# Two-layer transformer decoder with cross attention, routed experts and a feed-forward block

A Trainium2 kernel in raw Bass, and a series of changes to it. Each change is traced through the code, then its result is given.

The kernel runs four phases in turn on each engine: layer 0's self and cross attention, a routed expert block with 8 experts, layer 1's attention, and a mixture feed-forward that stores `out`. The tensor engine fills PSUM banks such as `score_ps`, `flip_ps`, `value_ps` and `job_ps`, and the scalar and vector engines read them back into SBUF. The attention is a software pipeline of units of four heads, in which a slot scores one unit, flips the unit from two slots before and forms values for the unit from three slots before. In the expert block, `turn` transposes an expert's rows, `up` and `down` are its two products, and most buffers alternate by the expert's parity `par`. Counting semaphores, written out by hand, order every buffer between engines and between instructions of one engine.

## The inputs

The reference program's inputs, by name, type and shape:

~~~text
x: float32 [8, 128, 128]
ctx_1024: float32 [8, 77, 128]
L0_attn_Wq: float32 [128, 128]
L0_attn_bq: float32 [128]
L0_attn_Wk: float32 [128, 128]
L0_attn_bk: float32 [128]
L0_attn_Wv: float32 [128, 128]
L0_attn_bv: float32 [128]
L0_attn_Wr: float32 [128, 512]
L0_attn_br: float32 [512]
L0_attn_Wo: float32 [128, 128]
L0_attn_bo: float32 [128]
L0_xattn_Wq: float32 [128, 1024]
L0_xattn_Wk: float32 [128, 1024]
L0_xattn_Wv: float32 [128, 1024]
L0_xattn_Wk_ip: float32 [128, 1024]
L0_xattn_Wv_ip: float32 [128, 1024]
L0_xattn_Wo: float32 [1024, 128]
L0_xattn_bo: float32 [128]
L0_ffn_Wr: float32 [128, 8]
L0_ffn_W1: float32 [8, 128, 512]
L0_ffn_W2: float32 [8, 512, 128]
L1_attn_w_in: float32 [384, 128]
L1_attn_b_in: float32 [384]
L1_attn_w_out: float32 [128, 128]
L1_attn_b_out: float32 [128]
L1_xattn_Wq: float32 [128, 1024]
L1_xattn_Wkv: float32 [128, 2048]
L1_xattn_Wo: float32 [1024, 128]
L1_xattn_g_in: float32 [128]
L1_xattn_g_out: float32 [128]
L1_xattn_null_kv: float32 [2, 64]
L1_ffn_gate_w: float32 [16, 128]
L1_ffn_w_gate: float32 [16, 128, 64]
L1_ffn_w_up: float32 [16, 128, 64]
L1_ffn_w_down: float32 [16, 64, 128]
L1_ffn_ws_gate: float32 [128, 64]
L1_ffn_ws_up: float32 [128, 64]
L1_ffn_ws_down: float32 [64, 128]
~~~

## The kernel

This version passes the check below. Parts that the changes do not touch are left out, as marked.

~~~python
from contextlib import ExitStack, nullcontext
import numpy as np
import concourse.bass as bass
from concourse import mybir
F32 = mybir.dt.float32
BF16 = mybir.dt.bfloat16
U32 = mybir.dt.uint32
ALU = mybir.AluOpType
ACT = mybir.ActivationFunctionType
AX_X = mybir.AxisListType.X
P = 128
BATCHES = 8
TOKENS = 128
D = 128
HEADS = 16
GROUP = 4
GROUPS = HEADS // GROUP
CTX = 77
XD = 64
VD = 8
LN_EPS = 1e-5
BANK = 512
EXPERTS = 8
CAP = int(1.25 * BATCHES * TOKENS / EXPERTS)
SLOTS = EXPERTS * CAP
HALF = CAP // 2
FB = 4
E2 = 16
M2 = 64
ROUTE_SCALE = 2.5
LAYERS = (
# ... lines 32 to 34 left out
X_SCALE = XD ** -0.5
# ... lines 36 to 41 left out
def attn_columns(layer):
    n = LAYERS[layer]["blocks"]
    return columns(("wq", n * P), ("wk", n * P), ("wv", D), ("wo", D), ("bv", D), ("bo", D), ("bq", n), ("bk", n))
X_COLS = columns(("wq", 1024), ("wk", 1024), ("wv", 1024), ("wo", 1024), ("row", D), ("col", 1), ("null", 1))
GU = E2 * M2 + M2
F_COLS = columns(("wg", E2 * M2), ("wu", E2 * M2), ("ws", 2 * M2), ("wd", 9 * D), ("gate", E2))
C_COLS = columns(("ident", P), ("rev8", BATCHES * EXPERTS), ("rev16", E2), ("token", BATCHES), ("wr", EXPERTS),
                 ("tri", P))
class Unit:
    def __init__(self, kind, batch, group, b, c):
        self.kind, self.batch, self.group, self.b, self.c = kind, batch, group, b, c
        self.par = c % 2
    def count(self, back=0):
        return self.b * 8 + (self.c + 1 - back)
    def half(self):
        return self.b * 4 + (self.c // 2 + 1)
CREDIT = 2
def turns(layer, u, back=0):
    if not LAYERS[layer]["own_values"]:
        return u.count(back)
    return u.batch * GROUPS + (u.group + 1 + CREDIT - back)
# ... lines 63 to 66 left out
def has_turned(layer, u):
    return LAYERS[layer]["own_values"] or not isinstance(u.b, int) or u.c >= 2
# ... lines 69 to 72 left out
class Job:
    def __init__(self, name, batch, b=0, c=0, per=0, before=None):
        self.name, self.batch, self.b, self.c, self.per, self.before = name, batch, b, c, per, before
        self.par = c % 2
    def count(self):
        return self.b * self.per + (self.c + 1)
# ... lines 79 to 92 left out
def after_loop(layer):
    qa, ka, qx, kx, vx, tx = job_names(layer)
    return [[(n, 6) for n in vx], [], [], [("ta", 7), ("ya", 7)] + [(n, 7) for n in kx] + [("xx", 7)] + [(n, 7) for n in qx],
            [], [], [(n, 7) for n in vx] + [(n, 6) for n in tx], [("yx", 6)],
            [], [], [(n, 7) for n in tx] + [("yx", 7)]]
PER_LOOP = [sum(map(len, in_loop(layer))) for layer in range(2)]
LOOPS = BATCHES - 2
def numbered(layer, slots, first, b, before):
    out, made = [], list(before)
    for slot in slots:
        out.append([])
        for name, k in slot:
            made.append(Job(name, b + k, b, first + len(made) - 2, PER_LOOP[layer], made[-2]))
            out[-1].append(made[-1])
    return out
def slots_before(layer):
    units = [Unit("a", k, g, 0, 4 * k + g) for k in range(2) for g in range(GROUPS)]
    jobs = numbered(layer, before_loop(layer), 0, 0, [None, None])
    return [(None, None, None, jobs[0])] + [
        (u, units[i - 2] if i >= 2 else None, units[i - 3] if i >= 3 else None, jobs[i + 1])
        for i, u in enumerate(units)]
def slots_loop(layer, b):
    first = sum(map(len, before_loop(layer)))
    units = [Unit("a", b + 1, g, b, 4 + g) for g in range(1, GROUPS)]
    units += [Unit("x", b, g, b, 8 + g) for g in range(GROUPS)] + [Unit("a", b + 2, g, b, 12 + g) for g in range(GROUPS)]
    return [(units[i + 3], units[i + 1], units[i], jobs) for i, jobs in enumerate(numbered(layer, in_loop(layer), first, b, [Job("qx0", b), Job("qx1", b)]))]
def slots_after(layer):
    first = sum(map(len, before_loop(layer))) + LOOPS * PER_LOOP[layer]
    n = 8 * (BATCHES - 1)
    units = [Unit("a", 7, g, 0, n - 4 + g) for g in range(1, GROUPS)]
    units += [Unit("x", 6 + k, g, 0, n + 4 * k + g) for k in range(2) for g in range(GROUPS)] + [None] * 3
    return [(units[i + 3], units[i + 1], units[i], jobs) for i, jobs in enumerate(numbered(layer, after_loop(layer), first, 0, [Job("qx0", 6), Job("qx1", 6)]))]
def decoder(nc, x, ctx_t, consts, attn, cross, null_v, w1, w2, ffn, out):
    stack = ExitStack()
    with stack:
        def sb(name, shape, dt=F32):
            return stack.enter_context(nc.sbuf_tensor(name, shape, dt))
        def sem(name):
            return stack.enter_context(nc.semaphore(name))
        const_sb = sb("const_sb", [P, C_COLS[1]])
        attn_sb = [sb(f"attn_sb{n}", [P, attn_columns(n)[1]]) for n in range(2)]
        cross_sb = [sb(f"cross_sb{n}", [P, X_COLS[1]]) for n in range(2)]
        ffn_sb = sb("ffn_sb", [P, F_COLS[1]])
        def cut(tensor, table, name):
            a, b = table[0][name]
            return tensor[:, a:b]
        ident = cut(const_sb, C_COLS, "ident")
        def wa(layer, name):
            return cut(attn_sb[layer], attn_columns(layer), name)
        def wx(layer, name):
            return cut(cross_sb[layer], X_COLS, name)
        xres = sb("xres", [P, BATCHES, D])
        cur_a = sb("cur_a", [P, D])
        cur_x = sb("cur_x", [P, D])
        ctx_cur = sb("ctx_cur", [P, CTX])
        xt_a = sb("xt_a", [P, TOKENS])
        xt_x = sb("xt_x", [P, TOKENS])
# ... lines 150 to 152 left out
        q_x = sb("q_x", [P, 8, TOKENS])
        k_x = sb("k_x", [P, 8, CTX + 1])
        v_x = sb("v_x", [CTX + 1, HEADS, XD + 1])
        negmax = sb("negmax", [P, 2, GROUP])
# ... lines 157 to 204 left out
        slots_dram = nc.dram_tensor("slots_dram", (SLOTS + BATCHES * TOKENS, D), F32).ap()
        outs_dram = nc.dram_tensor("outs_dram", (SLOTS, D), F32).ap()
# ... lines 207 to 220 left out
        bank = [stack.enter_context(nc.psum_tensor(f"bank{i}", [P, BANK], F32)) for i in range(8)]
# ... lines 222 to 245 left out
            def __init__(self, prefix, *names):
                for name in names:
                    self.__dict__[name] = sem(f"{prefix}_{name}")
# ... lines 249 to 254 left out
        def hold(eng, semaphore, value):
            eng.wait_ge(semaphore, value)
            eng.sem_inc(held, 1)
        def mm(out_ap, lhs, rhs, first=True, last=True):
            return nc.tensor.matmul(out_ap, lhs, rhs, start=first, stop=last)
        def static(v):
            return isinstance(v, int)
        def mixes(layer, u):
            return u.kind == "x" or not LAYERS[layer]["own_values"]
        def pe_unit_scores(pe, layer, s, u):
            cfg = LAYERS[layer]
            if u.group == 0:
                n = cfg["blocks"] // 4 if u.kind == "a" else 2
                pe.wait_ge(s.q_a if u.kind == "a" else s.q_x, (u.batch + 1) * n)
                pe.wait_ge(s.k_a if u.kind == "a" else s.k_x, (u.batch + 1) * n)
            if not static(u.b) or u.c >= 2:
                pe.wait_ge(s.probs, u.count(2))
# ... lines 272 to 281 left out
        def pe_unit_flip(pe, layer, s, u):
# ... lines 283 to 286 left out
            for i in range(GROUP):
                last = nc.tensor.transpose(flip_ps[u.par][0:keys, i * P:(i + 1) * P], probs[:, u.par, i, 0:keys], ident)
            last.then_inc(s.flipped, 1)
        def pe_unit_values(pe, layer, s, u):
            keys, v, w = (TOKENS, v_a, VD + 1) if u.kind == "a" else (LAYERS[layer]["keys"], v_x, XD + 1)
# ... lines 292 to 308 left out
        def pe_job(pe, layer, s, j):
# ... lines 310 to 345 left out
            elif name == "ta":
                if cfg["own_values"]:
                    pe.wait_ge(s.mixed, k + 1)
                else:
                    pe.wait_ge(s.divided, 8 * k + 4 if static(k) and k == 0 else 8 * k)
                last = nc.tensor.transpose(ps[:, 0:P], mix_a[:, :, :].rearrange("p h d -> p (h d)"), ident)
            elif name[0:2] == "tx":
                if cfg["own_values"]:
                    pe.wait_ge(s.divided, k * GROUPS + (GROUPS + CREDIT))
                else:
                    pe.wait_ge(s.divided, 8 * k + 12 if not static(k) or k < 7 else 64)
                n = int(name[2])
                flat = mix_x[:, :, :].rearrange("p h d -> p (h d)")
# ... lines 359 to 368 left out
            last.then_inc(s.job, 1)
        def pe_slot(pe, layer, s, scored, flipped, valued, jobs):
            if scored:
                pe_unit_scores(pe, layer, s, scored)
# ... lines 373 to 376 left out
            for j in jobs:
                pe_job(pe, layer, s, j)
        def pe_layer(pe, layer):
            s = sig[layer]
            pe.wait_ge(in_const, 16)
            pe.wait_ge(in_attn[layer], 16)
            if LAYERS[layer]["own_values"]:
                for semaphore in (s.flipped, s.values):
                    pe.sem_inc(semaphore, CREDIT)
            for slot in slots_before(layer):
                pe_slot(pe, layer, s, *slot)
            with pe.Fori(0, LOOPS) as b:
                for slot in slots_loop(layer, b):
                    pe_slot(pe, layer, s, *slot)
            for slot in slots_after(layer):
                pe_slot(pe, layer, s, *slot)
        def pe_experts(pe):
# ... lines 394 to 402 left out
            pe.wait_ge(moe.onehot, 1)
            cum = value_ps[1][:, 0:BATCHES * EXPERTS].rearrange("p (b e) -> p b e", b=BATCHES)
            mm(cum, tri_b[:], onehot_b[:, :, :], True, False)
            for i in range(BATCHES - 1):
                n = BATCHES - 1 - i
                last = mm(cum[:, i + 1:BATCHES, :], ones_b[:], onehot_b[:, i:i + 1, :].to_broadcast([P, n, EXPERTS]),
                          False, i == BATCHES - 2)
            last.then_inc(moe.cum, 1)
            def turn(e, par):
                pe.wait_ge(moe.slot_in1 if par else moe.slot_in0, e * 8 + (2 - par) * 8)
                for t in range(2):
                    last = nc.tensor.transpose(job_ps[par][:, t * HALF:(t + 1) * HALF], slot_in[:, par, t, :],
                                               ident[0:HALF, 0:HALF])
                last.then_inc(moe.flipped, 1)
            def up(e, par):
                pe.wait_ge(moe.slot_t, e + 1)
                pe.wait_ge(moe.w_in1 if par else moe.w_in0, e * 16 + (2 - par) * 16)
                if not static(e) or e > 0:
                    pe.wait_ge(moe.relu_s, e)
                    pe.wait_ge(moe.relu_v, e)
                for fb in range(FB):
                    last = mm(score_ps[fb // 2][:, (fb % 2) * CAP:(fb % 2 + 1) * CAP], w1_sb[:, par, fb * P:(fb + 1) * P],
                              slot_t[:, par, :])
                    if fb % 2:
                        last.then_inc(moe.up, 1)
            def down(e, par):
                pe.wait_ge(moe.relu_s, e + 1)
                pe.wait_ge(moe.relu_v, e + 1)
                if not static(e) or e > 1:
                    pe.wait_ge(moe.out_sb, e - 1)
                for t in range(2):
                    for fb in range(FB):
                        last = mm(value_ps[par][0:HALF, t * D:(t + 1) * D], hidden[:, fb, t * HALF:(t + 1) * HALF],
                                  w2_sb[:, par, fb, :], fb == 0, fb == FB - 1)
                last.then_inc(moe.down, 1)
            turn(0, 0)
            up(0, 0)
            turn(1, 1)
            down(0, 0)
            up(1, 1)
            turn(2, 0)
            down(1, 1)
            with pe.Fori(1, EXPERTS // 2 - 1) as i:
                up(i * 2, 0)
                turn(i * 2 + 1, 1)
                down(i * 2, 0)
                up(i * 2 + 1, 1)
                turn(i * 2 + 2, 0)
                down(i * 2 + 1, 1)
            up(EXPERTS - 2, 0)
            turn(EXPERTS - 1, 1)
            down(EXPERTS - 2, 0)
            up(EXPERTS - 1, 1)
            down(EXPERTS - 1, 1)
        def pe_ffn(pe):
            pe.wait_ge(in_ffn, 16)
            gate_w, ws = cut(ffn_sb, F_COLS, "gate"), cut(ffn_sb, F_COLS, "ws")
            wg, wu, wd = (cut(ffn_sb, F_COLS, n) for n in ("wg", "wu", "wd"))
            def turn(k):
                pe.wait_ge(f.cur, k + 1)
                if not static(k) or k > 0:
                    pe.wait_ge(f.gate_sb, k)
                nc.tensor.transpose(job_ps[0][:, 0:P], cur_a[:], ident).then_inc(f.turned, 1)
            def up(k):
                pe.wait_ge(f.xt, k + 1)
                mm(job_ps[0][:, 0:E2], xt_f[:], gate_w)
                mm(job_ps[0][:, E2:E2 + 2 * M2], xt_f[:], ws).then_inc(f.gate, 1)
                for c in range(2):
                    if not static(k) or k > 0:
                        pe.wait_ge(f.hid, k * 2 - 1 + c)
                    mm(up_ps[c][0][:, :], xt_f[:], wg[:, c * BANK:(c + 1) * BANK])
                    mm(up_ps[c][1][:, :], xt_f[:], wu[:, c * BANK:(c + 1) * BANK]).then_inc(f.up0 if c == 0 else f.up1, 1)
            def down(k):
                if not static(k) or k > 0:
                    pe.wait_ge(f.y, k)
                hold(pe, f.hid_s, k + 1)
                nc.tensor.transpose(job_ps[1][0:M2, D:D + P], hid_s2[:], ident).then_inc(f.flip_s, 1)
                for c in range(2):
                    pe.wait_ge(f.routed, k * 2 + (1 + c))
                    for i in range(4):
                        last = nc.tensor.transpose(value_ps[c][:, i * P:(i + 1) * P], hid_r[:, c, i * P:(i + 1) * P], ident)
                    last.then_inc(f.flip0 if c == 0 else f.flip1, 1)
                pe.wait_ge(f.ht_s, k + 1)
                mm(job_ps[1][:, 0:D], ht_s[:], wd[0:M2, 8 * D:9 * D], True, False)
                for i in range(8):
                    if i % 4 == 0:
                        pe.wait_ge(f.ht1 if i else f.ht0, k + 1)
                    last = mm(job_ps[1][:, 0:D], ht[:, i, :], wd[:, i * D:(i + 1) * D], False, i == 7)
                last.then_inc(f.down, 1)
            turn(0)
            up(0)
            turn(1)
            with pe.Fori(1, BATCHES - 1) as k:
                up(k)
                turn(k + 1)
                down(k - 1)
            up(BATCHES - 1)
            down(BATCHES - 2)
            down(BATCHES - 1)
        def act_unit_exp(act, layer, s, u):
# ... lines 503 to 507 left out
            elif has_turned(layer, u):
                act.wait_ge(s.flipped, turns(layer, u, 2))
            for i in range(GROUP):
                last = nc.scalar.activation(to[:, u.par, i, 0:keys], score_ps[u.par][:, i * P:i * P + keys], ACT.Exp,
                                            bias=negmax[:, u.par, i:i + 1])
            last.then_inc(s.probs, 1)
        def act_unit_flip_out(act, layer, s, u):
            keys = TOKENS if u.kind == "a" else LAYERS[layer]["keys"]
            act.wait_ge(s.flipped, turns(layer, u))
            if has_turned(layer, u):
                act.wait_ge(s.values, turns(layer, u, 2))
            nc.scalar.copy(probs_t[0:keys, u.par, :, :],
                           flip_ps[u.par][0:keys, :].rearrange("p (h t) -> p h t", h=GROUP)).then_inc(s.flip_out_s, 1)
        def act_job(act, layer, s, j):
# ... lines 522 to 543 left out
            else:
                n = int(name[2])
                done = nc.scalar.mul(k_x[:, 4 * n:4 * n + 4, 0:CTX], blocks[:, :, 0:CTX], X_SCALE), s.k_x
            done[0].then_inc(done[1], 1)
        def act_slot(act, layer, s, scored, flipped, valued, jobs):
            if scored:
                act_unit_exp(act, layer, s, scored)
            if flipped and flipped.par == 1 and mixes(layer, flipped):
                act_unit_flip_out(act, layer, s, flipped)
            for j in jobs:
                act_job(act, layer, s, j)
        def act_layer(act, layer):
            s = sig[layer]
            act.wait_ge(ready_kb, layer + 1)
            if LAYERS[layer]["own_values"]:
                act.sem_inc(s.flip_out_s, CREDIT // 2)
            for slot in slots_before(layer):
                act_slot(act, layer, s, *slot)
            with act.Fori(0, LOOPS) as b:
                for slot in slots_loop(layer, b):
                    act_slot(act, layer, s, *slot)
            for slot in slots_after(layer):
                act_slot(act, layer, s, *slot)
        def act_experts(act):
            for i in range(2):
                act.wait_ge(moe.turned1 if i else moe.turned0, 1)
                nc.scalar.copy(x2t[:, 4 * i:4 * i + 4, :], flip_ps[i][:, :].rearrange("p (b t) -> p b t", b=4)).then_inc(moe.x2t, 1)
            act.wait_ge(moe.centred, 1)
            nc.scalar.activation(lg["exp"][:], lg["centred"][:], ACT.Exp).then_inc(moe.exp, 1)
            def one(e, par):
                act.wait_ge(moe.flipped, e + 1)
                nc.scalar.copy(slot_t[:, par, :], job_ps[par][:, 0:CAP]).then_inc(moe.slot_t, 1)
            def relu(e):
                act.wait_ge(moe.up, e * 2 + 1)
                if not static(e) or e > 0:
                    act.wait_ge(moe.down, e)
                nc.scalar.activation(hidden[:, 0:2, :], score_ps[0][:, 0:2 * CAP].rearrange("p (n t) -> p n t", n=2), ACT.Relu)\
                    .then_inc(moe.relu_s, 1)
            one(0, 0)
            relu(0)
            one(1, 1)
            with act.Fori(0, EXPERTS // 2 - 1) as i:
                relu(i * 2 + 1)
                one(i * 2 + 2, 0)
                relu(i * 2 + 2)
                one(i * 2 + 3, 1)
            relu(EXPERTS - 1)
        def act_ffn(act):
            def turn(k):
                act.wait_ge(f.turned, k + 1)
                nc.scalar.copy(xt_f[:], job_ps[0][:, 0:P]).then_inc(f.xt, 1)
            def squash(k):
                act.wait_ge(f.gate_sb, k + 1)
                nc.scalar.activation(r16["exp"][:], gate_sb[:, 0:E2], ACT.Exp, scale=-1.0).then_inc(f.exp, 1)
                nc.scalar.activation(tanh_s[:], gate_sb[:, E2:E2 + M2], ACT.Tanh, scale=0.5).then_inc(f.tanh_s, 1)
                for c in range(2):
                    act.wait_ge(f.up1 if c else f.up0, k + 1)
                    nc.scalar.activation(tanh_g[:, c, :], up_ps[c][0][:, :], ACT.Tanh, scale=0.5).then_inc(f.tanh, 1)
            def flip(k):
                act.wait_ge(f.flip_s, k + 1)
                nc.scalar.copy(ht_s[:], job_ps[1][0:M2, D:D + P]).then_inc(f.ht_s, 1)
                for c in range(2):
                    act.wait_ge(f.flip1 if c else f.flip0, k + 1)
                    nc.scalar.copy(ht[:, 4 * c:4 * c + 4, :], value_ps[c][:, :].rearrange("p (n t) -> p n t", n=4))\
                        .then_inc(f.ht1 if c else f.ht0, 1)
            turn(0)
            squash(0)
            turn(1)
            with act.Fori(1, BATCHES - 1) as k:
                squash(k)
                turn(k + 1)
                flip(k - 1)
            squash(BATCHES - 1)
            flip(BATCHES - 2)
            flip(BATCHES - 1)
# ... lines 619 to 624 left out
        def dve_unit_flip_out(dve, layer, s, u):
            keys = TOKENS if u.kind == "a" else LAYERS[layer]["keys"]
            dve.wait_ge(s.flipped, turns(layer, u))
            if has_turned(layer, u):
                dve.wait_ge(s.values, turns(layer, u, 2))
            nc.vector.tensor_copy(probs_t[0:keys, u.par, :, :],
                                  flip_ps[u.par][0:keys, :].rearrange("p (h t) -> p h t", h=GROUP)).then_inc(s.flip_out_v, 1)
        def dve_unit_sum(dve, layer, s, u):
            hs = heads_of(layer, u)
            dve.wait_ge(s.probs, u.count())
            nc.vector.tensor_reduce(sums_a[:, hs.start:hs[-1] + 1:hs.step], probs_a[:, u.par, :, :], axis=AX_X, op=ALU.add)\
                .then_inc(s.summed, 1)
        def dve_own_values(dve, s, u):
            k = u.batch
            dve.wait_ge(s.summed, k * GROUPS + (GROUPS + CREDIT))
            nc.vector.reciprocal(inv_a[:], sums_a[:]).then_inc(s.weigh, 1)
            dve.wait_ge(s.weigh, k * 2 + 1)
            nc.vector.tensor_tensor(weight_a[:], sums_a[:], inv_a[:], ALU.mult).then_inc(s.weigh, 1)
            if not static(k) or k > 0:
                dve.wait_ge(s.mixt_a, k)
            dve.wait_ge(s.v_a, k + 1)
            dve.wait_ge(s.weigh, k * 2 + 2)
            nc.vector.tensor_tensor(mix_a[:, :, :], v_a[:, :, 0:VD], weight_a[:].unsqueeze(2).to_broadcast([P, HEADS, VD]), ALU.mult)\
                .then_inc(s.mixed, 1)
        def dve_unit_rsum(dve, layer, s, u):
            w = (VD if u.kind == "a" else XD) + 1
            dve.wait_ge(s.values, turns(layer, u))
            nc.vector.reciprocal(rsum[:, u.par, :].unsqueeze(2),
                                 value_ps[u.par][:, 0:GROUP * w].rearrange("p (h d) -> p h d", h=GROUP)[:, :, w - 1:w])\
                .then_inc(s.rsum, 1)
        def dve_unit_divide(dve, layer, s, u):
            w, mix = (VD, mix_a) if u.kind == "a" else (XD, mix_x)
            if u.kind == "a" and u.group == 0 and static(u.batch) and u.batch == 1:
                dve.wait_ge(s.mixt_a, 1)
            dve.wait_ge(s.rsum, turns(layer, u))
            hs = heads_of(layer, u)
            nc.vector.tensor_tensor(mix[:, hs.start:hs[-1] + 1:hs.step, :],
                                    value_ps[u.par][:, 0:GROUP * (w + 1)].rearrange("p (h d) -> p h d", h=GROUP)[:, :, 0:w],
                                    rsum[:, u.par, :].unsqueeze(2).to_broadcast([P, GROUP, w]), ALU.mult)\
                .then_inc(s.divided, 1)
# ... lines 665 to 674 left out
        def dve_job(dve, layer, s, j):
# ... lines 676 to 699 left out
            elif name == "ya":
                dve.wait_ge(s.biased, k + 1)
                nc.vector.tensor_tensor(y["a"][:], ps[:, 0:D], xres[:, bass.ds(k, 1), :].rearrange("p b d -> p (b d)"), ALU.add)\
                    .then_inc(s.y_a, 1)
                dve.wait_ge(s.y_a, k + 1)
                dve_stats(dve, s, "a", y["a"][:], k).then_inc(s.mv_a, 1)
                if cfg["stable"]:
                    dve.wait_ge(s.ya2, k + 1)
                    dve_stable(dve, s, "s", normed[:], k)
            elif cfg["stable"]:
                if static(k) and k == BATCHES - 1:
                    dve.wait_ge(s.normed_x, k)
                nc.vector.tensor_copy(y["x"][:], ps[:, 0:D]).then_inc(s.y_x, 1)
                dve.wait_ge(s.y_x, k * 2 + 1)
                dve_stable(dve, s, "z", y["x"][:], k)
                dve.wait_ge(s.y_x, k * 2 + 2)
                dve_stats(dve, s, "x", y["x"][:], k).then_inc(s.mv_x, 1)
            else:
                if static(k) and k == BATCHES - 1:
                    dve.wait_ge(s.normed_x, k)
                nc.vector.tensor_tensor(y["x"][:], ps[:, 0:D], xres[:, bass.ds(k, 1), :].rearrange("p b d -> p (b d)"), ALU.add)\
                    .then_inc(s.y_x, 1)
                dve.wait_ge(s.y_x, k + 1)
                dve_stats(dve, s, "x", y["x"][:], k).then_inc(s.mv_x, 1)
        def dve_slot(dve, layer, s, scored, flipped, valued, jobs):
            if scored:
                dve_unit_max(dve, layer, s, scored)
            if valued and mixes(layer, valued):
                dve_unit_rsum(dve, layer, s, valued)
            if flipped and not mixes(layer, flipped):
                dve_unit_sum(dve, layer, s, flipped)
                if flipped.group == GROUPS - 1:
                    dve_own_values(dve, s, flipped)
            elif flipped and flipped.par == 0:
                dve_unit_flip_out(dve, layer, s, flipped)
            if valued and mixes(layer, valued):
                dve_unit_divide(dve, layer, s, valued)
            for j in jobs:
                dve_job(dve, layer, s, j)
        def dve_layer(dve, layer):
            s = sig[layer]
            dve.wait_ge(in_attn[layer], 16)
            nb = LAYERS[layer]["blocks"]
            if LAYERS[layer]["stable"]:
                dve.wait_ge(in_cross[layer], 16)
                dve.sem_inc(s.flip_out_v, CREDIT // 2)
                for semaphore in (s.rsum, s.divided, s.summed):
                    dve.sem_inc(semaphore, CREDIT)
                nc.vector.tensor_scalar(k_x[:, :, CTX:CTX + 1], wx(layer, "null").unsqueeze(1).to_broadcast([P, 8, 1]), X_SCALE,
                                        None, ALU.mult)
            nc.vector.tensor_scalar(kb_scaled[:, 0:nb], wa(layer, "bk"), LAYERS[layer]["scale"], None, ALU.mult)\
                .then_inc(ready_kb, 1)
            for slot in slots_before(layer):
                dve_slot(dve, layer, s, *slot)
            with dve.Fori(0, LOOPS) as b:
                for slot in slots_loop(layer, b):
                    dve_slot(dve, layer, s, *slot)
            for slot in slots_after(layer):
                dve_slot(dve, layer, s, *slot)
        def dve_experts(dve):
            count = [0]
            def step(ins):
                count[0] += 1
                ins.then_inc(moe.chain, 1)
                dve.wait_ge(moe.chain, count[0])
            def wide(t):
                return t[:].unsqueeze(2).to_broadcast([P, BATCHES, EXPERTS])
            logits = value_ps[0][:, 0:BATCHES * EXPERTS].rearrange("p (b e) -> p b e", b=BATCHES)
            rev = cut(const_sb, C_COLS, "rev8").rearrange("p (b e) -> p b e", b=BATCHES)
            nc.vector.tensor_copy(tri_b[:], cut(const_sb, C_COLS, "tri"))
            dve.wait_ge(moe.logits, 1)
            step(nc.vector.tensor_reduce(tok["max"][:], logits, axis=AX_X, op=ALU.max))
            nc.vector.tensor_tensor(lg["centred"][:], logits, wide(tok["max"]), ALU.subtract).then_inc(moe.centred, 1)
            dve.wait_ge(moe.centred, 1)
# ... lines 774 to 798 left out
            def relu(e):
                dve.wait_ge(moe.up, e * 2 + 2)
                if not static(e) or e > 0:
                    dve.wait_ge(moe.down, e)
                nc.vector.tensor_scalar(hidden[:, 2:4, :], score_ps[1][:, 0:2 * CAP].rearrange("p (n t) -> p n t", n=2), 0.0, None,
                                        ALU.max).then_inc(moe.relu_v, 1)
            def out_copy(i, e, par):
                dve.wait_ge(moe.down, e + 1)
                if not static(i) or i > 0:
                    dve.wait_ge(moe.stored1 if par else moe.stored0, i * 16)
                nc.vector.tensor_copy(slot_out[:, par, :, :], value_ps[par][0:HALF, 0:2 * D].rearrange("p (t d) -> p t d", t=2))\
                    .then_inc(moe.out_sb, 1)
            relu(0)
            out_copy(0, 0, 0)
# ... lines 813 to 827 left out
            for i in range(BATCHES):
                nc.vector.tensor_scalar(xres[:, i, :], y8[:, i, :], mv8[:, i, 0:1], rstd8[:, i:i + 1], ALU.subtract, ALU.mult)\
                    .then_inc(moe.done, 1)
        def tile_of(k):
            return xres[:, bass.ds(k, 1), :].rearrange("p b d -> p (b d)")
        def dve_ffn(dve):
            rev = cut(const_sb, C_COLS, "rev16")
            N_ROUTE = 13
            def gates(k):
                dve.wait_ge(f.gate, k + 1)
                nc.vector.tensor_copy(gate_sb[:], job_ps[0][:, 0:E2 + 2 * M2]).then_inc(f.gate_sb, 1)
            def route(k):
                done = [0]
                def step(ins):
                    done[0] += 1
                    ins.then_inc(f.chain, 1)
                    dve.wait_ge(f.chain, k * N_ROUTE + done[0])
                def first_best(best, place, from_, key):
                    step(nc.vector.tensor_reduce(r1[best][:], from_, axis=AX_X, op=ALU.max))
# ... lines 847 to 880 left out
            def end(k):
                dve.wait_ge(f.down, k + 1)
                if not static(k) or k > 0:
                    dve.wait_ge(f.normed, k)
# ... lines 885 to 900 left out
        def steps_of(gp, semaphore, k, n):
            done = [0]
            def step(ins):
                done[0] += 1
                assert done[0] <= n
                ins.then_inc(semaphore, 1)
                hold(gp, semaphore, k * n + done[0])
            return step
        def gp_scale(gp, step, var):
            step(gp.tensor_scalar(ve[:], var, LN_EPS, None, ALU.add))
            step(gp.tensor_tensor(rstd[:], ve[:], minus_half[:], ALU.pow))
        def gp_norm(gp, step, dst, kind, src):
            gp_scale(gp, step, mv[kind][:, 1:2])
            return gp.tensor_scalar(dst, src, mv[kind][:, 0:1], rstd[:], ALU.subtract, ALU.mult)
# ... lines 915 to 944 left out
        def gp_after_x(gp, layer, s, k):
# ... lines 946 to 955 left out
            step(gp_norm(gp, step, normed[:], "x", y["x"][:]))
            gp.tensor_copy(tile_of(k), normed[:]).then_inc(s.normed_x, 1)
        def gp_layer(gp, layer):
            s = sig[layer]
            gp.wait_ge(in_attn[layer], 16)
            gp.wait_ge(in_cross[layer], 16)
            gp.wait_ge(ready_ones, 1)
            gp_take(gp, layer, s, 0)
            gp_take(gp, layer, s, 1)
            gp_after_a(gp, layer, s, 0)
            with gp.Fori(0, LOOPS) as b:
                gp_take(gp, layer, s, b + 2)
                gp_after_a(gp, layer, s, b + 1)
                gp_after_x(gp, layer, s, b)
            gp_after_a(gp, layer, s, 7)
            gp_after_x(gp, layer, s, 6)
            gp_after_x(gp, layer, s, 7)
        def gp_experts(gp):
            gp.wait_ge(sig[0].normed_x, BATCHES)
            gp.memset(ones_b[:], 1.0).then_inc(moe.ready, 1)
            gp.wait_ge(moe.put, 1)
            gp.wait_ge(moe.cleared, 16)
            for i in range(BATCHES):
                gp.indirect_dma_start(out=slots_dram[:, :], out_offset=bass.IndirectOffsetOnAxis(ap=put_at[:, i:i + 1], axis=0),
                                      in_=xres[:, i, :], in_offset=None).then_inc(moe.scattered, 16)
            gp.wait_ge(moe.stored0, 8 * EXPERTS)
            gp.wait_ge(moe.stored1, 8 * EXPERTS)
            for i in range(BATCHES):
                gp.indirect_dma_start(out=back[:, i, :], out_offset=None, in_=outs_dram[:, :],
                                      in_offset=bass.IndirectOffsetOnAxis(ap=get_at[:, i:i + 1], axis=0)).then_inc(moe.gathered, 16)
            gp.wait_ge(moe.mv, 1)
            gp.tensor_scalar(ve8[:], mv8[:, :, 1], LN_EPS, None, ALU.add).then_inc(moe.gp, 1)
            gp.wait_ge(moe.gp, 1)
            gp.tensor_tensor(rstd8[:], ve8[:], half8[:], ALU.pow).then_inc(moe.rstd, 1)
            gp.wait_ge(moe.done, BATCHES)
        def gp_ffn(gp):
            def take(k):
                if not static(k) or k > 0:
                    hold(gp, f.turned, k)
                gp.tensor_copy(cur_a[:], tile_of(k)).then_inc(f.cur, 1)
            def routes(k):
                hold(gp, f.route, k + 1)
                n = BANK // M2
                for c in range(2):
                    if not static(k) or k > 0:
                        hold(gp, f.flip1 if c else f.flip0, k)
                    hold(gp, f.hid, k * 2 + (1 + c))
                    gp.tensor_tensor(hid_r[:, c, :].rearrange("p (e m) -> p e m", e=n), hid[:, c, :].rearrange("p (e m) -> p e m", e=n),
                                     r16["route"][:, c * n:(c + 1) * n].unsqueeze(2).to_broadcast([P, n, M2]), ALU.mult)\
                        .then_inc(f.routed, 1)
            def norm(k):
                hold(gp, f.mv, k + 1)
                step = steps_of(gp, f.gp, k, 2)
                gp_scale(gp, step, mv["x"][:, 1:2])
                if not static(k) or k > 0:
                    hold(gp, f.out, k * 16)
                gp.tensor_scalar(out_sb[:], y_f[:], mv["x"][:, 0:1], rstd[:], ALU.subtract, ALU.mult).then_inc(f.normed, 1)
            gp.wait_ge(in_ffn, 16)
            take(0)
            take(1)
            routes(0)
            take(2)
            routes(1)
            norm(0)
            with gp.Fori(2, BATCHES - 1) as k:
                take(k + 1)
                routes(k)
                norm(k - 1)
            routes(BATCHES - 1)
            norm(BATCHES - 2)
            norm(BATCHES - 1)
        def sp_layer(sp, layer):
            s = sig[layer]
            if layer:
                sp.wait_ge(sig[0].job, BATCHES * PER_LOOP[0])
            sp.dma_start(ctx_cur[:], ctx_t[:, 0:1, :].rearrange("p b c -> p (b c)")).then_inc(s.ctx, 16)
            with sp.Fori(1, BATCHES) as k:
                sp.wait_ge(s.v_x, k * 2)
                sp.dma_start(ctx_cur[:], ctx_t[:, bass.ds(k, 1), :].rearrange("p b c -> p (b c)")).then_inc(s.ctx, 16)
        def sp_experts(sp):
            def weights(e, par):
                w_in = moe.w_in1 if par else moe.w_in0
                sp.dma_start(w1_sb[:, par:par + 1, :], w1[bass.ds(e, 1), :, :].rearrange("e d f -> d e f")).then_inc(w_in, 16)
                sp.dma_start(w2_sb[:, par, :, :], w2[bass.ds(e, 1), :, :].rearrange("e (b f) d -> f (e b) d", f=P)).then_inc(w_in, 16)
            def slots(e, par):
                sp.dma_start(slot_in[:, par, :, :], slots_dram[bass.ds(e * CAP, CAP), :].rearrange("(t p) d -> p t d", p=HALF))\
                    .then_inc(moe.slot_in1 if par else moe.slot_in0, 16)
            def store(e, par):
                sp.wait_ge(moe.out_sb, e + 1)
                sp.dma_start(outs_dram[bass.ds(e * CAP, CAP), :].rearrange("(t p) d -> p t d", p=HALF), slot_out[:, par, :, :])\
                    .then_inc(moe.stored1 if par else moe.stored0, 16)
            weights(0, 0)
            weights(1, 1)
            sp.wait_ge(moe.scattered, 16 * BATCHES)
            slots(0, 0)
            slots(1, 1)
            with sp.Fori(0, EXPERTS // 2 - 1) as i:
                for par in range(2):
                    sp.wait_ge(moe.down, i * 2 + (1 + par))
                    weights(i * 2 + (2 + par), par)
                    slots(i * 2 + (2 + par), par)
                    store(i * 2 + par, par)
            store(EXPERTS - 2, 0)
            store(EXPERTS - 1, 1)
        def sp_ffn(sp):
            with sp.Fori(0, BATCHES) as k:
                sp.wait_ge(f.normed, k + 1)
                sp.dma_start(out[bass.ds(k, 1), :, :].rearrange("b t d -> t (b d)"), out_sb[:]).then_inc(f.out, 16)
            sp.wait_ge(f.out, 16 * BATCHES)
        block = stack.enter_context(nc.Block())
        @block.sync
        def _(sp):
            sp.dma_start(attn_sb[0][:], attn[0]).then_inc(in_attn[0], 16)
            sp.dma_start(xres[:], x.rearrange("b t d -> t b d")).then_inc(in_x, 16)
            sp.dma_start(const_sb[:], consts).then_inc(in_const, 16)
            sp.dma_start(cross_sb[0][:], cross[0]).then_inc(in_cross[0], 16)
            sp.dma_start(attn_sb[1][:], attn[1]).then_inc(in_attn[1], 16)
            sp.dma_start(cross_sb[1][:], cross[1]).then_inc(in_cross[1], 16)
            sp.dma_start(v_x[CTX:CTX + 1, :, 0:XD], null_v).then_inc(in_null, 16)
            sp.dma_start(ffn_sb[:], ffn).then_inc(in_ffn, 16)
            sp.wait_ge(ready_ones, 1)
            sp.dma_start(slots_dram[0:SLOTS, :].rearrange("(p n) d -> p (n d)", p=P), zeros[:]).then_inc(moe.cleared, 16)
            sp_layer(sp, 0)
            sp_experts(sp)
            sp_layer(sp, 1)
            sp_ffn(sp)
        @block.tensor
        def _(pe):
            pe_layer(pe, 0)
            pe_experts(pe)
            pe_layer(pe, 1)
            pe_ffn(pe)
        @block.scalar
        def _(act):
            act_layer(act, 0)
            act_experts(act)
            act_layer(act, 1)
            act_ffn(act)
        @block.vector
        def _(dve):
            dve_layer(dve, 0)
            dve_experts(dve)
            dve_layer(dve, 1)
            dve_ffn(dve)
        @block.gpsimd
        def _(gp):
            gp.memset(minus_half[:], -0.5)
            gp.memset(half8[:], -0.5)
            gp.memset(zeros[:], 0.0)
            gp.memset(v_a[:, :, VD:VD + 1], 1.0)
            gp.memset(v_x[:, :, XD:XD + 1], 1.0).then_inc(ready_ones, 1)
            gp.wait_ge(in_x, 16)
            gp_layer(gp, 0)
            gp_experts(gp)
            gp_layer(gp, 1)
            gp_ffn(gp)
def pad_heads(w, per_head, step, blocks):
    rows = w.shape[0]
    out = np.zeros((rows, HEADS, step), w.dtype)
    out[:, :, 0:per_head] = w
    return out.reshape(rows, blocks * P)
def lay_attn0(i):
    def both(w, r):
        return np.concatenate([r.reshape(-1, HEADS, 32), w.reshape(-1, HEADS, 8)], axis=2)
    wq, wk = (pad_heads(both(i[f"L0_attn_W{n}"], i["L0_attn_Wr"]), 40, 64, 8) for n in "qk")
    bq, bk = (pad_heads(both(i[f"L0_attn_b{n}"], i["L0_attn_br"]), 40, 64, 8).reshape(8, P).T for n in "qk")
    rows = [np.broadcast_to(i[f"L0_attn_b{n}"], (P, D)) for n in "vo"]
    return np.concatenate([wq, wk, i["L0_attn_Wv"], i["L0_attn_Wo"], *rows, bq, bk], axis=1)
def lay_attn1(i):
    w = i["L1_attn_w_in"].T.reshape(D, HEADS, 3, 8)
    bias = i["L1_attn_b_in"].reshape(1, HEADS, 3, 8)
    wq, wk = (pad_heads(w[:, :, n], 8, 32, 4) for n in range(2))
    bq, bk = (pad_heads(bias[:, :, n], 8, 32, 4).reshape(4, P).T for n in range(2))
    rows = [np.broadcast_to(bias[:, :, 2].reshape(D), (P, D)), np.broadcast_to(i["L1_attn_b_out"], (P, D))]
    return np.concatenate([wq, wk, w[:, :, 2].reshape(D, D), i["L1_attn_w_out"].T, *rows, bq, bk], axis=1)
def lay_cross(wq, wk, wv, wo, row, col, null_key):
    wo = wo.reshape(8, P, D).transpose(1, 0, 2).reshape(P, 8 * D)
    return np.concatenate([wq, wk, wv, wo, np.broadcast_to(row, (P, D)), col.reshape(P, 1),
                           np.tile(null_key, 2).reshape(P, 1)], axis=1)
def lay_ffn(i):
    def wide(w):
        return w.transpose(1, 0, 2).reshape(D, E2 * M2)
    down = np.zeros((9 * P, D), np.float32)
    down[0:E2 * M2] = i["L1_ffn_w_down"].reshape(E2 * M2, D)
    down[E2 * M2:GU] = i["L1_ffn_ws_down"]
    down = down.reshape(9, P, D).transpose(1, 0, 2).reshape(P, 9 * D)
    return np.concatenate([wide(i["L1_ffn_w_gate"]), wide(i["L1_ffn_w_up"]), i["L1_ffn_ws_gate"], i["L1_ffn_ws_up"],
                           down, i["L1_ffn_gate_w"].T], axis=1)
def lay_consts(wr):
    f = np.float32
    rows = [np.broadcast_to(np.tile(np.arange(EXPERTS, 0, -1, dtype=f), BATCHES), (P, BATCHES * EXPERTS)),
# ... lines 1147 to 1149 left out
def kernel(**inputs):
# ... lines 1151 to 1171 left out
    a = {n: nc.dram_tensor(n, v.shape, mybir.dt.from_np(v.dtype), kind="ExternalInput").ap() for n, v in arrays.items()}
    out = nc.dram_tensor("out", (BATCHES, TOKENS, D), F32, kind="ExternalOutput").ap()
# ... lines 1174 to 1177 left out
~~~

## The check

Each version is built for the chip and then run in the instruction-level simulator with its race detector on. The run must end, and the outputs must be finite and agree with the reference within bounds. A version can fail by a data race (a PSUM bank conflict among them), a semaphore race, a deadlock, NaN or inf, wrong values, a read of memory that it has not written, or a refusal by the build. The simulator fills memory that was never written with NaN and refuses most reads of bytes that still belong to an earlier tile.

## Change 1, to the kernel above

~~~diff
--- before.py
+++ after.py
@@ -122,7 +122,7 @@
     units = [Unit("a", 7, g, 0, n - 4 + g) for g in range(1, GROUPS)]
     units += [Unit("x", 6 + k, g, 0, n + 4 * k + g) for k in range(2) for g in range(GROUPS)] + [None] * 3
     return [(units[i + 3], units[i + 1], units[i], jobs) for i, jobs in enumerate(numbered(layer, after_loop(layer), first, 0, [Job("qx0", 6), Job("qx1", 6)]))]
-def decoder(nc, x, ctx_t, consts, attn, cross, null_v, w1, w2, ffn, out):
+def decoder(nc, x, ctx_t, consts, attn, cross, null_v, w1, w2, ffn, out, stop=9):
     stack = ExitStack()
     with stack:
         def sb(name, shape, dt=F32):
@@ -429,7 +429,7 @@
                 pe.wait_ge(moe.relu_s, e + 1)
                 pe.wait_ge(moe.relu_v, e + 1)
                 if not static(e) or e > 1:
-                    pe.wait_ge(moe.out_sb, e - 1)
+                    pe.wait_ge(moe.out_sb, e + par - 1 if static(e) else e)
                 for t in range(2):
                     for fb in range(FB):
                         last = mm(value_ps[par][0:HALF, t * D:(t + 1) * D], hidden[:, fb, t * HALF:(t + 1) * HALF],
@@ -439,19 +439,13 @@
             up(0, 0)
             turn(1, 1)
             down(0, 0)
-            up(1, 1)
-            turn(2, 0)
-            down(1, 1)
-            with pe.Fori(1, EXPERTS // 2 - 1) as i:
-                up(i * 2, 0)
-                turn(i * 2 + 1, 1)
-                down(i * 2, 0)
+            with pe.Fori(0, EXPERTS // 2 - 1) as i:
                 up(i * 2 + 1, 1)
                 turn(i * 2 + 2, 0)
                 down(i * 2 + 1, 1)
-            up(EXPERTS - 2, 0)
-            turn(EXPERTS - 1, 1)
-            down(EXPERTS - 2, 0)
+                up(i * 2 + 2, 0)
+                turn(i * 2 + 3, 1)
+                down(i * 2 + 2, 0)
             up(EXPERTS - 1, 1)
             down(EXPERTS - 1, 1)
         def pe_ffn(pe):
@@ -745,8 +739,7 @@
                 dve.sem_inc(s.flip_out_v, CREDIT // 2)
                 for semaphore in (s.rsum, s.divided, s.summed):
                     dve.sem_inc(semaphore, CREDIT)
-                nc.vector.tensor_scalar(k_x[:, :, CTX:CTX + 1], wx(layer, "null").unsqueeze(1).to_broadcast([P, 8, 1]), X_SCALE,
-                                        None, ALU.mult)
+                nc.vector.tensor_copy(k_x[:, :, CTX:CTX + 1], wx(layer, "null").unsqueeze(1).to_broadcast([P, 8, 1]))
             nc.vector.tensor_scalar(kb_scaled[:, 0:nb], wa(layer, "bk"), LAYERS[layer]["scale"], None, ALU.mult)\
                 .then_inc(ready_kb, 1)
             for slot in slots_before(layer):
@@ -1076,27 +1069,43 @@
             sp.wait_ge(ready_ones, 1)
             sp.dma_start(slots_dram[0:SLOTS, :].rearrange("(p n) d -> p (n d)", p=P), zeros[:]).then_inc(moe.cleared, 16)
             sp_layer(sp, 0)
-            sp_experts(sp)
-            sp_layer(sp, 1)
-            sp_ffn(sp)
+            if stop > 1:
+                sp_experts(sp)
+            if stop > 2:
+                sp_layer(sp, 1)
+            if stop > 4:
+                sp_ffn(sp)
+            if stop < 5:
+                sp.wait_ge(*{1: (sig[0].normed_x, 8), 2: (moe.done, 8), 3: (sig[1].normed_x, 8)}[stop])
+                sp.dma_start(out.rearrange("b t d -> t b d"), xres[:]).then_inc(out_done, 16)
+                sp.wait_ge(out_done, 16)
         @block.tensor
         def _(pe):
             pe_layer(pe, 0)
-            pe_experts(pe)
-            pe_layer(pe, 1)
-            pe_ffn(pe)
+            if stop > 1:
+                pe_experts(pe)
+            if stop > 2:
+                pe_layer(pe, 1)
+            if stop > 4:
+                pe_ffn(pe)
         @block.scalar
         def _(act):
             act_layer(act, 0)
-            act_experts(act)
-            act_layer(act, 1)
-            act_ffn(act)
+            if stop > 1:
+                act_experts(act)
+            if stop > 2:
+                act_layer(act, 1)
+            if stop > 4:
+                act_ffn(act)
         @block.vector
         def _(dve):
             dve_layer(dve, 0)
-            dve_experts(dve)
-            dve_layer(dve, 1)
-            dve_ffn(dve)
+            if stop > 1:
+                dve_experts(dve)
+            if stop > 2:
+                dve_layer(dve, 1)
+            if stop > 4:
+                dve_ffn(dve)
         @block.gpsimd
         def _(gp):
             gp.memset(minus_half[:], -0.5)
@@ -1106,9 +1115,12 @@
             gp.memset(v_x[:, :, XD:XD + 1], 1.0).then_inc(ready_ones, 1)
             gp.wait_ge(in_x, 16)
             gp_layer(gp, 0)
-            gp_experts(gp)
-            gp_layer(gp, 1)
-            gp_ffn(gp)
+            if stop > 1:
+                gp_experts(gp)
+            if stop > 2:
+                gp_layer(gp, 1)
+            if stop > 4:
+                gp_ffn(gp)
 def pad_heads(w, per_head, step, blocks):
     rows = w.shape[0]
     out = np.zeros((rows, HEADS, step), w.dtype)
~~~

The change re-rolls the `pe_experts` loop, alters the `moe.out_sb` count that `down` awaits, adds a `stop` argument guarding later phases, and fills the null column of `k_x` by `tensor_copy` instead of a multiply by `X_SCALE`. Two things are to be checked: whether each `down` overwrites `value_ps[par]` only after `out_copy` has read it, and whether the null column of `k_x` carries the same scale as its other columns.

`down(e, par)` writes `value_ps[par]`; `out_copy` reads it and raises `moe.out_sb` by 1. The loop runs `i` = 0, 1, 2, so its `down` calls serve experts 1 to 6 and await `e` copies, and `down(EXPERTS - 1, 1)` awaits 7 + 1 - 1 = 7. The previous expert in `value_ps[par]` is `e - 2`, whose copy brings the count to `e - 1`, so each wait covers it. The copy for `e - 1` awaits `moe.down` at `e`, which the preceding `down` raises. This place holds.

`X_SCALE = XD ** -0.5` with `XD = 64` is 1/8. The scalar engine fills columns 0 to 76 with `nc.scalar.mul(k_x[:, 4 * n:4 * n + 4, 0:CTX], blocks[:, :, 0:CTX], X_SCALE)`. Column 77 is now a plain copy of `wx(layer, "null")`, which `lay_cross` packs as `np.tile(null_key, 2)`; the kernel above multiplied that same packed column by `X_SCALE`.

The null key's score is therefore 8 times its proper size beside 77 scaled ones. The exponentials weigh the null value wrongly in each head, with nothing to stop the run, and the outputs disagree with the reference.

Verdict: it gives wrong values.

Result: the version gave wrong values.

~~~text
output 0 (8, 128, 128): relative error 1.035e+00 (under 2e-2 is asked for); farthest at (5, 72, 33): 2.6225993633270264 for -2.440781831741333
~~~

## Change 2, to the kernel above

~~~diff
--- before.py
+++ after.py
@@ -122,7 +122,7 @@
     units = [Unit("a", 7, g, 0, n - 4 + g) for g in range(1, GROUPS)]
     units += [Unit("x", 6 + k, g, 0, n + 4 * k + g) for k in range(2) for g in range(GROUPS)] + [None] * 3
     return [(units[i + 3], units[i + 1], units[i], jobs) for i, jobs in enumerate(numbered(layer, after_loop(layer), first, 0, [Job("qx0", 6), Job("qx1", 6)]))]
-def decoder(nc, x, ctx_t, consts, attn, cross, null_v, w1, w2, ffn, out):
+def decoder(nc, x, ctx_t, consts, attn, cross, null_v, w1, w2, ffn, out, stop=9):
     stack = ExitStack()
     with stack:
         def sb(name, shape, dt=F32):
@@ -429,7 +429,7 @@
                 pe.wait_ge(moe.relu_s, e + 1)
                 pe.wait_ge(moe.relu_v, e + 1)
                 if not static(e) or e > 1:
-                    pe.wait_ge(moe.out_sb, e - 1)
+                    pe.wait_ge(moe.out_sb, e + par - 1 if static(e) else e)
                 for t in range(2):
                     for fb in range(FB):
                         last = mm(value_ps[par][0:HALF, t * D:(t + 1) * D], hidden[:, fb, t * HALF:(t + 1) * HALF],
@@ -439,19 +439,13 @@
             up(0, 0)
             turn(1, 1)
             down(0, 0)
-            up(1, 1)
-            turn(2, 0)
-            down(1, 1)
-            with pe.Fori(1, EXPERTS // 2 - 1) as i:
-                up(i * 2, 0)
-                turn(i * 2 + 1, 1)
-                down(i * 2, 0)
+            with pe.Fori(0, EXPERTS // 2 - 1) as i:
                 up(i * 2 + 1, 1)
                 turn(i * 2 + 2, 0)
                 down(i * 2 + 1, 1)
-            up(EXPERTS - 2, 0)
-            turn(EXPERTS - 1, 1)
-            down(EXPERTS - 2, 0)
+                up(i * 2 + 2, 0)
+                turn(i * 2 + 3, 1)
+                down(i * 2 + 2, 0)
             up(EXPERTS - 1, 1)
             down(EXPERTS - 1, 1)
         def pe_ffn(pe):
@@ -1076,9 +1070,16 @@
             sp.wait_ge(ready_ones, 1)
             sp.dma_start(slots_dram[0:SLOTS, :].rearrange("(p n) d -> p (n d)", p=P), zeros[:]).then_inc(moe.cleared, 16)
             sp_layer(sp, 0)
-            sp_experts(sp)
-            sp_layer(sp, 1)
-            sp_ffn(sp)
+            if stop > 1:
+                sp_experts(sp)
+            if stop > 2:
+                sp_layer(sp, 1)
+            if stop > 4:
+                sp_ffn(sp)
+            if stop < 5:
+                sp.wait_ge(*{1: (sig[0].normed_x, 8), 2: (moe.done, 8), 3: (sig[1].normed_x, 8)}[stop])
+                sp.dma_start(out.rearrange("b t d -> t b d"), xres[:]).then_inc(out_done, 16)
+                sp.wait_ge(out_done, 16)
         @block.tensor
         def _(pe):
             pe_layer(pe, 0)
@@ -1088,15 +1089,21 @@
         @block.scalar
         def _(act):
             act_layer(act, 0)
-            act_experts(act)
-            act_layer(act, 1)
-            act_ffn(act)
+            if stop > 1:
+                act_experts(act)
+            if stop > 2:
+                act_layer(act, 1)
+            if stop > 4:
+                act_ffn(act)
         @block.vector
         def _(dve):
             dve_layer(dve, 0)
-            dve_experts(dve)
-            dve_layer(dve, 1)
-            dve_ffn(dve)
+            if stop > 1:
+                dve_experts(dve)
+            if stop > 2:
+                dve_layer(dve, 1)
+            if stop > 4:
+                dve_ffn(dve)
         @block.gpsimd
         def _(gp):
             gp.memset(minus_half[:], -0.5)
@@ -1106,9 +1113,12 @@
             gp.memset(v_x[:, :, XD:XD + 1], 1.0).then_inc(ready_ones, 1)
             gp.wait_ge(in_x, 16)
             gp_layer(gp, 0)
-            gp_experts(gp)
-            gp_layer(gp, 1)
-            gp_ffn(gp)
+            if stop > 1:
+                gp_experts(gp)
+            if stop > 2:
+                gp_layer(gp, 1)
+            if stop > 4:
+                gp_ffn(gp)
 def pad_heads(w, per_head, step, blocks):
     rows = w.shape[0]
     out = np.zeros((rows, HEADS, step), w.dtype)
~~~

The change re-rolls the `pe_experts` loop to start at expert 1, alters the `moe.out_sb` count that `down` awaits, and adds a `stop` argument guarding later phases on every engine but the tensor engine. Two things are to be checked: whether the loop and its edges give each expert exactly one `up`, `turn` and `down`, and whether each `moe.out_sb` wait protects `value_ps[par]` and can be met.

Before the loop stand `turn(0, 0)`, `up(0, 0)`, `turn(1, 1)` and `down(0, 0)`. The loop makes 3 trips: `up` and `down` take experts 1 and 2, 3 and 4, 5 and 6, while `turn` takes 2 and 3, 4 and 5, 6 and 7. `up(EXPERTS - 1, 1)` and `down(EXPERTS - 1, 1)` finish expert 7, so each of the three serves all 8 experts once. From expert 2 on, each `turn(e, par)` follows `up(e - 1)`, which awaits `moe.slot_t` at `e`, so the scalar engine has read expert `e - 2` out of `job_ps[par]`.

In the loop `down` awaits `moe.out_sb` at `e`, and for expert 7 at 7 + 1 - 1 = 7. That count covers the copy of expert `e - 2`, the last to use `value_ps[par]`. The copy that brings the count to `e` awaits `moe.down` at `e`, raised by the `down` before. It may also await the store of expert `e - 3`, which awaits `moe.out_sb` at `e - 2`, so no wait needs itself.

With `stop=9` the tests `stop > 1`, `stop > 2` and `stop > 4` are true and `stop < 5` is false. All five engines issue all four phases.

Verdict: it passes the check.

Result: the version passed the check.

## Change 3, on top of change 2

This one passes the check and is taken as given; a later change starts from it.

~~~diff
--- before.py
+++ after.py
@@ -1070,22 +1070,18 @@
             sp.wait_ge(ready_ones, 1)
             sp.dma_start(slots_dram[0:SLOTS, :].rearrange("(p n) d -> p (n d)", p=P), zeros[:]).then_inc(moe.cleared, 16)
             sp_layer(sp, 0)
-            if stop > 1:
-                sp_experts(sp)
-            if stop > 2:
-                sp_layer(sp, 1)
-            if stop > 4:
-                sp_ffn(sp)
-            if stop < 5:
-                sp.wait_ge(*{1: (sig[0].normed_x, 8), 2: (moe.done, 8), 3: (sig[1].normed_x, 8)}[stop])
-                sp.dma_start(out.rearrange("b t d -> t b d"), xres[:]).then_inc(out_done, 16)
-                sp.wait_ge(out_done, 16)
+            sp_experts(sp)
+            sp_layer(sp, 1)
+            sp_ffn(sp)
         @block.tensor
         def _(pe):
             pe_layer(pe, 0)
-            pe_experts(pe)
-            pe_layer(pe, 1)
-            pe_ffn(pe)
+            if stop > 1:
+                pe_experts(pe)
+            if stop > 2:
+                pe_layer(pe, 1)
+            if stop > 4:
+                pe_ffn(pe)
         @block.scalar
         def _(act):
             act_layer(act, 0)
~~~

## Change 4, to the kernel above

~~~diff
--- before.py
+++ after.py
@@ -449,9 +449,9 @@
                 up(i * 2 + 1, 1)
                 turn(i * 2 + 2, 0)
                 down(i * 2 + 1, 1)
-            up(EXPERTS - 2, 0)
-            turn(EXPERTS - 1, 1)
-            down(EXPERTS - 2, 0)
+                up(i * 2 + 2, 0)
+                turn(i * 2 + 3, 1)
+                down(i * 2 + 2, 0)
             up(EXPERTS - 1, 1)
             down(EXPERTS - 1, 1)
         def pe_ffn(pe):
~~~

The change moves the `up`, `turn` and `down` calls that followed the `pe_experts` loop into its body, rewritten in terms of `i`, and leaves the loop's bounds and earlier calls as they are. Two things are to be checked: whether each expert gets exactly one `up`, `turn` and `down`, and whether the counts of `moe.up`, `moe.flipped` and `moe.down` match what the other engines await.

`with pe.Fori(1, EXPERTS // 2 - 1) as i` makes two trips, `i` = 1 and 2. Trip 1 now ends with `up(4, 0)`, `turn(5, 1)` and `down(4, 0)`; trip 2 begins with `up(i * 2, 0)`, `turn(i * 2 + 1, 1)` and `down(i * 2, 0)`, which are the same three calls. Expert 4 gets two `up` and two `down`, and expert 5 two `turn`.

The first `turn(5, 1)` raises `moe.flipped` to 6, which lets the scalar engine's `one(5, 1)` read `job_ps[1]`. The tensor engine's next waits that the scalar engine answers are `moe.relu_s` at 5 in `down(4, 0)`, and `moe.slot_t` at 5 and `moe.relu_s` at 4 in the repeated `up(4, 0)`. On the scalar engine `relu(4)` stands before `one(5, 1)`, so none of these counts shows that read complete, as `moe.slot_t` at 6 would. The repeated `turn(5, 1)` awaits `moe.slot_in1` at 48, already reached, and writes `job_ps[1]` unordered against the read.

The counts fail too: nine calls each put `moe.up` at 18 and `moe.flipped` and `moe.down` at 9, against 16, 8 and 8 for eight experts. That would release later steps one call early; the collision in the PSUM bank comes first.

Verdict: it fails with a data race.

Result: the version failed with a data race.

~~~text
PsumBankConflict: PSUM bank conflict (core 0): PE WRITE(bank7) and the earlier Activation READ(bank7) both use PSUM bank 7, partitions 0-31, and nothing orders them: the earlier instruction is Activation instruction #422 and engine PE is only synchronized with Activation instructions through #421. Two engines may not access one 2048-byte PSUM bank within the same 32-partition quadrant at the same time, reads included and whether or not their bytes overlap (here partitions 0-127 on Activation and 0-127 on PE): the bank is one single-ported RAM per partition and the hardware does not arbitrate. On trn2 the NEFF runs to completion and NRT reports TRAINIUM_NC_ERROR_TYPE_PSUM_COLLISION (NRT_EXEC_COMPLETED_WITH_ERR, code 1004), a colliding read can return corrupted data and a colliding Activation or DVE write is mostly dropped; measured for every pairing of a PE write, an Activation read or write and a DVE read or write in one block, clean across quadrants and across banks. Order the two with a semaphore wait, or put them on different banks. (neuron-cc's scheduler fences such pairs, in a pass concourse does not run; Tile serializes the accesses to each PSUM bank.)
[cut]
~~~

## Change 5, on top of change 2

~~~diff
--- before.py
+++ after.py
@@ -429,7 +429,7 @@
                 pe.wait_ge(moe.relu_s, e + 1)
                 pe.wait_ge(moe.relu_v, e + 1)
                 if not static(e) or e > 1:
-                    pe.wait_ge(moe.out_sb, e + par - 1 if static(e) else e)
+                    pe.wait_ge(moe.out_sb, e - 1)
                 for t in range(2):
                     for fb in range(FB):
                         last = mm(value_ps[par][0:HALF, t * D:(t + 1) * D], hidden[:, fb, t * HALF:(t + 1) * HALF],
@@ -1083,9 +1083,12 @@
         @block.tensor
         def _(pe):
             pe_layer(pe, 0)
-            pe_experts(pe)
-            pe_layer(pe, 1)
-            pe_ffn(pe)
+            if stop > 1:
+                pe_experts(pe)
+            if stop > 2:
+                pe_layer(pe, 1)
+            if stop > 4:
+                pe_ffn(pe)
         @block.scalar
         def _(act):
             act_layer(act, 0)
~~~

The change sets the `moe.out_sb` wait in `down` to `e - 1` for static and loop experts alike, and puts `stop` guards around the tensor engine's later phases. Two things are to be checked: whether a count of `e - 1` means that `out_copy` has read the `value_ps[par]` that `down` overwrites, and whether the tensor engine issues the same phases as the other engines at the default `stop`.

`out_copy` for expert `e` reads `value_ps[par]` after `dve.wait_ge(moe.down, e + 1)` and raises `moe.out_sb` by 1 on completion; `store` likewise takes a count of `e + 1` to mean that expert `e` is copied. A count of `e - 1` therefore covers experts 0 to `e - 2`. `down(e, par)` overwrites the bank that expert `e - 2`, of the same parity, used, so the count is exactly enough.

In the loop, experts 2 to 6 await 1 to 5, and the static `down(EXPERTS - 1, 1)` awaits 6. Expert 1 awaits 0, which holds at once, and no earlier expert used `value_ps[1]`. By this count alone the copy of expert `e - 1` may still be running, but it reads the other element of `value_ps`; `pe_ffn` fills each element 512 columns wide, a whole bank.

The default is `stop=9`, so `stop > 1`, `stop > 2` and `stop > 4` are all true on the tensor engine. It issues `pe_layer`, `pe_experts`, `pe_layer` and `pe_ffn`, matching the phases of the other four engines, whose guards on those phases are true as well. Both places hold.

Verdict: it passes the check.

Result: the version passed the check.

## Change 6, on top of change 5

~~~diff
--- before.py
+++ after.py
@@ -429,7 +429,7 @@
                 pe.wait_ge(moe.relu_s, e + 1)
                 pe.wait_ge(moe.relu_v, e + 1)
                 if not static(e) or e > 1:
-                    pe.wait_ge(moe.out_sb, e - 1)
+                    pe.wait_ge(moe.out_sb, e + par - 1 if static(e) else e)
                 for t in range(2):
                     for fb in range(FB):
                         last = mm(value_ps[par][0:HALF, t * D:(t + 1) * D], hidden[:, fb, t * HALF:(t + 1) * HALF],
@@ -1101,12 +1101,9 @@
         @block.vector
         def _(dve):
             dve_layer(dve, 0)
-            if stop > 1:
-                dve_experts(dve)
-            if stop > 2:
-                dve_layer(dve, 1)
-            if stop > 4:
-                dve_ffn(dve)
+            dve_experts(dve)
+            dve_layer(dve, 1)
+            dve_ffn(dve)
         @block.gpsimd
         def _(gp):
             gp.memset(minus_half[:], -0.5)
~~~

The change sets the `moe.out_sb` wait in `down` to `e + par - 1` for static experts and `e` for loop experts, and removes the `stop` guards from the vector engine's block. Two things are to be checked: whether `out_copy` can reach each awaited count without needing the `down` that waits, and whether the vector engine issues the same phases as the other engines at the default `stop`.

In the loop, `down` serves experts 1 to 6 and awaits `moe.out_sb` at `e`; the static `down(EXPERTS - 1, 1)` awaits 7 + 1 - 1 = 7, and `down(0, 0)` skips the wait. The copy that brings the count to `e` is expert `e - 1`'s. It awaits `moe.down` at `e`, which `down(e - 1)` raises earlier on the same queue; the Trainium skill's TensorE page says matmuls complete in program order.

Where its `i` is above 0, that copy also awaits `moe.stored0` or `moe.stored1` at `i * 16`. The newest store it needs is expert `e - 3`'s, and `store` for that one awaits `moe.out_sb` at `e - 2`. That count lies below `e`, and `moe.down` at `e` comes from earlier calls, so nothing leads back to the waiting `down`. A count of `e` also covers expert `e - 2`, the last user of `value_ps[par]`.

The vector engine now calls `dve_layer(dve, 0)`, `dve_experts(dve)`, `dve_layer(dve, 1)` and `dve_ffn(dve)` without a test. On the other engines `stop` is 9, so `stop > 1`, `stop > 2` and `stop > 4` hold and `stop < 5` does not. All five issue the same four phases.

Verdict: it passes the check.

Result: the version passed the check.

## Change 7, on top of change 3

~~~diff
--- before.py
+++ after.py
@@ -439,13 +439,19 @@
             up(0, 0)
             turn(1, 1)
             down(0, 0)
-            with pe.Fori(0, EXPERTS // 2 - 1) as i:
+            up(1, 1)
+            turn(2, 0)
+            down(1, 1)
+            with pe.Fori(1, EXPERTS // 2 - 1) as i:
+                up(i * 2, 0)
+                turn(i * 2 + 1, 1)
+                down(i * 2, 0)
                 up(i * 2 + 1, 1)
                 turn(i * 2 + 2, 0)
                 down(i * 2 + 1, 1)
-                up(i * 2 + 2, 0)
-                turn(i * 2 + 3, 1)
-                down(i * 2 + 2, 0)
+            up(EXPERTS - 2, 0)
+            turn(EXPERTS - 1, 1)
+            down(EXPERTS - 2, 0)
             up(EXPERTS - 1, 1)
             down(EXPERTS - 1, 1)
         def pe_ffn(pe):
@@ -722,12 +728,12 @@
                 dve_unit_rsum(dve, layer, s, valued)
             if flipped and not mixes(layer, flipped):
                 dve_unit_sum(dve, layer, s, flipped)
-                if flipped.group == GROUPS - 1:
-                    dve_own_values(dve, s, flipped)
             elif flipped and flipped.par == 0:
                 dve_unit_flip_out(dve, layer, s, flipped)
             if valued and mixes(layer, valued):
                 dve_unit_divide(dve, layer, s, valued)
+            elif valued and valued.group == GROUPS - 1:
+                dve_own_values(dve, s, valued)
             for j in jobs:
                 dve_job(dve, layer, s, j)
         def dve_layer(dve, layer):
@@ -739,8 +745,7 @@
                 dve.sem_inc(s.flip_out_v, CREDIT // 2)
                 for semaphore in (s.rsum, s.divided, s.summed):
                     dve.sem_inc(semaphore, CREDIT)
-                nc.vector.tensor_scalar(k_x[:, :, CTX:CTX + 1], wx(layer, "null").unsqueeze(1).to_broadcast([P, 8, 1]), X_SCALE,
-                                        None, ALU.mult)
+                nc.vector.tensor_copy(k_x[:, :, CTX:CTX + 1], wx(layer, "null").unsqueeze(1).to_broadcast([P, 8, 1]))
             nc.vector.tensor_scalar(kb_scaled[:, 0:nb], wa(layer, "bk"), LAYERS[layer]["scale"], None, ALU.mult)\
                 .then_inc(ready_kb, 1)
             for slot in slots_before(layer):
@@ -1076,12 +1081,9 @@
         @block.tensor
         def _(pe):
             pe_layer(pe, 0)
-            if stop > 1:
-                pe_experts(pe)
-            if stop > 2:
-                pe_layer(pe, 1)
-            if stop > 4:
-                pe_ffn(pe)
+            pe_experts(pe)
+            pe_layer(pe, 1)
+            pe_ffn(pe)
         @block.scalar
         def _(act):
             act_layer(act, 0)
~~~

The change restores the earlier `pe_experts` loop, calls `dve_own_values` for the valued unit instead of the flipped one, fills the null column of `k_x` by `tensor_copy`, and drops the tensor engine's `stop` guards. Two things are to be checked: whether `sums_a` stays unwritten by a later `dve_unit_sum` until `dve_own_values` has read it, and whether the null column of `k_x` carries the other columns' scale.

`slots_before` pairs unit `i` as scored with `units[i - 2]` as flipped and `units[i - 3]` as valued. In the layer with `own_values`, the slot `i` = 6 has flipped unit 4, which is batch 1's group 0, and valued unit 3, which is batch 0's group 3. `dve_slot` first runs `dve_unit_sum` for unit 4, writing that group's heads in `sums_a`, and then `dve_own_values` for batch 0, whose `reciprocal` reads all of `sums_a`.

`s.summed` starts at `CREDIT` = 2, and batch 0 awaits `GROUPS + CREDIT` = 6, which its own four sums supply. Unit 4's sum is the fifth and would make it 7. Nothing awaits that count before the read, so the read races the write just before it on the queue. The Trainium skill's VectorE page states that the drain between two such instructions does not make a read after a write safe.

The null column is a second fault: `k_x[:, :, CTX:CTX + 1]` takes the packed key without `X_SCALE` = 1/8, while the other 77 columns carry it. That shows only when outputs are compared; the race on `sums_a` is met first.

Verdict: it fails with a data race.

Result: the version failed with a data race.

~~~text
RaceCondition: Single-core race (core 0)
READ(sums_a) without proper synchronization with prior op WRITE(sums_a) which is DVE instruction #424, but this READ is only synchronized with DVE instructions through #422.
Prior Instruction I-3054 : DVE TensorReduce wait:S[probs_1]>=5 out=[dt.float32@sums_a_set:[[16, 128], [4, 4]]] in=[dt.float32@probs_a_set:[[1024, 128], [128, 4], [1, 128]]] op=AluOpType.add axis=AxisListType.X  update:S[summed_1]++1
Current Instruction I-3056 : DVE Reciprocal wait:S[summed_1]>=6 out=[dt.float32@inv_a_set:[[16, 128], [1, 16]]] in=[dt.float32@sums_a_set:[[16, 128], [1, 16]]]  update:S[weigh_1]++1
~~~
